# A change to a kernel

A Trainium2 kernel in raw Bass. Each change is traced through the code before it is run; then its result is given, and at the end why.

## The inputs

From the reference program:

~~~python
kernel_name = 'mk_xattn_ffn_d1_seqx_r4_236a9b'
_drawn_inputs = setup_inputs
def setup_inputs(seed: int=0):
    np.random.seed(seed)
    _w = jnp.asarray
    def _rec_inputs():
        import jax
        import jax.numpy as jnp
        _rk = jax.random.key(seed)
        x = -0.0002928 + 1 * jax.random.normal(jax.random.fold_in(_rk, 1), (2, 1024, 256), jnp.float32)
        _lenS = 1024 - jax.random.randint(jax.random.fold_in(_rk, 7), (2,), 0, max(1, 1024 // 4) + 1, jnp.int32)
        _lenS2 = 154 - jax.random.randint(jax.random.fold_in(_rk, 8), (2,), 0, max(1, 154 // 4) + 1, jnp.int32)
        _ctx_1024P = jax.random.normal(jax.random.fold_in(_rk, 11), (2, 16, 256), jnp.float32)
        _ctx_1024c = jax.random.dirichlet(jax.random.fold_in(_rk, 511), 0.3 * jnp.ones((16,), jnp.float32), (2, 154))
        _ctx_1024t = jnp.einsum('bsk,bkd->bsd', _ctx_1024c, _ctx_1024P)
        _ctx_1024t = _ctx_1024t * jax.lax.rsqrt(jnp.mean(jnp.square(_ctx_1024t)) + 1e-12) * 0.953939
        ctx_1024 = 0.000227908 + 0.99994 * (_ctx_1024t + 0.3 * jax.random.normal(jax.random.fold_in(_rk, 611), (2, 154, 256), jnp.float32))
        return (x, ctx_1024)
    x, ctx_1024 = _rec_inputs()
    def _L0_xattn_setup():
        import jax, jax.numpy as jnp
        import numpy as np
        HEADS = 16
        key = jax.random.key(seed)
        ks = jax.random.split(key, 6)
        b, n, m, dim = (2, 512, 128, 256)
        s = dim ** (-0.5)
        return {'x': jax.random.normal(ks[0], (b, n, dim), jnp.float32), 'mem': jax.random.normal(ks[1], (b, m, dim), jnp.float32), 'Wq': jax.random.normal(ks[2], (dim, dim), jnp.float32) * s, 'Wkv': jax.random.normal(ks[3], (dim, 2 * dim), jnp.float32) * s, 'Wout': jax.random.normal(ks[4], (dim, dim), jnp.float32) * s, 'bout': jnp.zeros((dim,), jnp.float32)}
    _L0_xattn_all = _L0_xattn_setup()
    _L0_xattn_in = {k: v for k, v in _L0_xattn_all.items() if k in ('Wq', 'Wkv', 'Wout', 'bout')}
    del _L0_xattn_all
    def _L0_ffn_setup():
        import jax, jax.numpy as jnp
        import numpy as np
        key = jax.random.key(seed)
        k0, k1, k2, k3 = jax.random.split(key, 4)
        B, S, D, F, E = (8, 512, 256, 512, 8)
        x = jax.random.normal(k0, (B, S, D), dtype=jnp.float32)
        Wg = jax.random.normal(k1, (D, E), dtype=jnp.float32) * 0.02
        W1 = jax.random.normal(k2, (E, D, F), dtype=jnp.float32) * 0.02
        W2 = jax.random.normal(k3, (E, F, D), dtype=jnp.float32) * 0.02
        return {'x': x, 'Wg': Wg, 'W1': W1, 'W2': W2}
    _L0_ffn_all = _L0_ffn_setup()
    _L0_ffn_in = {k: v for k, v in _L0_ffn_all.items() if k in ('Wg', 'W1', 'W2')}
    del _L0_ffn_all
    return {'x': x, 'ctx_1024': ctx_1024, 'L0_xattn_Wq': _L0_xattn_in['Wq'], 'L0_xattn_Wkv': _L0_xattn_in['Wkv'], 'L0_xattn_Wout': _L0_xattn_in['Wout'], 'L0_xattn_bout': _L0_xattn_in['bout'], 'L0_ffn_Wg': _L0_ffn_in['Wg'], 'L0_ffn_W1': _L0_ffn_in['W1'], 'L0_ffn_W2': _L0_ffn_in['W2']}
def setup_inputs(seed=0):
    import zlib
    import numpy as np
    out = dict(_drawn_inputs(seed))
    spreads = {'L0_xattn_bout': (0.0, 0.1)}
    factors = {'L0_ffn_Wg': 4.095, 'L0_ffn_W1': 3.907, 'L0_ffn_W2': 3.83}
    for name, (base, spread) in spreads.items():
        noise = np.random.default_rng([zlib.crc32(name.encode()), seed]).standard_normal(out[name].shape)
        drawn = base * np.exp(spread * noise) if base else spread * noise
        out[name] = jnp.asarray(drawn.astype(out[name].dtype))
    for name, factor in factors.items():
        out[name] = (out[name] * factor).astype(out[name].dtype)
    return out
~~~

## The kernel

This version passes the check below. Parts that the changes do not touch are left out, as marked.

~~~python
from contextlib import ExitStack
import concourse.bass as bass
from concourse import mybir
F32 = mybir.dt.float32
BF16 = mybir.dt.bfloat16
I32 = mybir.dt.int32
U32 = mybir.dt.uint32
ALU = mybir.AluOpType
ACT = mybir.ActivationFunctionType
AX = mybir.AxisListType
P = 128
NB = 2
S = 1024
M = 154
D = 256
KT = D // P
H = 16
HD = D // H
NG = 4
GH = H // NG
J = M + S
JT = -(-J // P)
JP = JT * P
QT = S // P
T = NB * S
TT = T // P
E = 8
F = 512
FT = F // P
CAP = T // E
NS = (T + E * (P - 1)) // P + 1
SCALE = float(HD) ** -0.5
EPS = 1e-5
NPROD = 6
QPART = [0, 0, 1, 1, 0, 2]
KPART = [0, 1, 0, 1, 2, 0]
LAG = 8
NPIECES = 3
XW = 2 * D
RING = 4
NS = -(-NS // RING) * RING
NS_MOST = (T // P + E // 2) // RING * RING
NOWHERE = 1 << 20
KROWS = NPROD * HD
SROWS = KROWS + 2
VC = 32
SAFE = 40.0
NEG = -1.0e30
def first_query(t):
    return max(0, t * P - M)
STEP_TILES = [[0], [1], [2], [3, 8, 9], [4, 7], [5, 6]]
assert sorted(sum(STEP_TILES, [])) == list(range(JT))
STEPS = []
# ... lines 54 to 60 left out
NSTEP = len(STEPS)
def max_pieces(qt):
    width, out = M + P * (qt + 1), []
    while width > 0:
        n = min(512, width)
        out.append((width - n, n))
        width -= n
    return out[::-1]
NPIECE = sum(len(max_pieces(qt)) for qt in range(QT))
def split_at_bank(c0, c1):
    out = []
    while c0 < c1:
        c = min(c1, (c0 // 512 + 1) * 512)
        out.append((c0, c))
        c0 = c
    return out
def halves(pieces):
    cut = min(range(1, len(pieces)), key=lambda i: abs(sum(p[2] - p[1] for p in pieces[:i]) - sum(p[2] - p[1] for p in pieces[i:])))
    return pieces[:cut], pieces[cut:]
VALUE_PIECES = [halves(sorted(((t, a, z, c0 - q0) for (t, q0, c0) in step for (a, z) in split_at_bank(q0, S)),
                              key=lambda p: -p[1])) for step in STEPS]
def xattn_ffn(nc, x, ctx, Wq, Wkv, Wout, bout, Wg, W1, W2, out, rows_d, qd, kd, force_shift=False):
    es = ExitStack()
    with es:
        def sb(name, shape, dt=F32):
            return es.enter_context(nc.sbuf_tensor(name, shape, dt))
        def sem(name):
            return es.enter_context(nc.semaphore(name))
# ... lines 89 to 92 left out
        VN = NB * JT * D
        v_all = wts[:, E * KT * F + E * FT * D - VN:].rearrange("p (b t n) -> p b t n", b=NB, t=JT)
        E_EARLY = (E * FT * D - VN) // (FT * D)
# ... lines 96 to 119 left out
        rows = flat[:, :].rearrange("p (t n) -> p t n", t=TT)
# ... lines 121 to 132 left out
        ident = sb("ident", [P, P])
# ... lines 134 to 138 left out
        before = sb("before", [P, P], BF16)
# ... lines 140 to 155 left out
        ps = es.enter_context(nc.psum_tensor("ps", [P, 4096], F32))
        def bank(i):
            return ps[:, 512 * i:512 * i + 512]
# ... lines 159 to 180 left out
        dve_step = sem("dve_step")
# ... lines 182 to 217 left out
        xn2_done = sem("xn2_done")
        xt2_ready = sem("xt2_ready")
        xt2_done = sem("xt2_done")
# ... lines 221 to 225 left out
        cnt_done = sem("cnt_done")
        tot_ready = sem("tot_ready")
        sel_done = sem("sel_done")
# ... lines 229 to 244 left out
        def jobs_of(b):
            jobs = [("t", b, q4, k) for q4 in range(2) for k in range(KT)] + [("c", b)]
            for m in range(KT):
                jobs += [("q", b, m, n0, 512) for n0 in range(0, S, 512)]
                jobs += [("k", b, m, n0, min(512, J - n0)) for n0 in range(0, J, 512)]
            return jobs + [("v", b, t) for t in range(0, JT, 2)]
        JOBS = jobs_of(0) + jobs_of(1)
        NBK = 7
        QK = [n for n, j in enumerate(JOBS) if j[0] in "qk"]
        TR = [n for n, j in enumerate(JOBS) if j[0] in "tc"]
        VJ = [n for n, j in enumerate(JOBS) if j[0] == "v"]
        PER_HALF = 5
        PER_B = PER_HALF * KT
        def stores(slot, n):
            return len([i for i in range(n) if i % NPIECES == slot])
        work_at = [0]
        def work(n):
            a = mid[:, work_at[0]:work_at[0] + n]
            work_at[0] += n
            assert work_at[0] <= NB * NG * S
            return a
# ... lines 266 to 274 left out
        xt2_sb = piece_f[:, 4 * D:6 * D].rearrange("p (a n) -> p a n", a=2)
        w1c_sb = [piece_f[:, i * KT * F:(i + 1) * KT * F] for i in range(2)]
        TE = TT * E
        route = [[v_st[i][:, :, :, :].rearrange("p t h c -> p (t h c)"), 0] for i in range(2)]
        def rwork(i, n):
            buf, at = route[i]
            route[i][1] += n
            assert route[i][1] <= JT * GH * VC
            return buf[:, at:at + n]
        r_probs = rwork(0, TE)
        r_max = rwork(0, TT)
        r_PT = rwork(0, P)
        r_junk = rwork(0, P)
        r_eq = rwork(0, P)
        r_sel = rwork(0, P)
# ... lines 290 to 295 left out
        r_exp = rwork(1, NS)
        r_i128 = rwork(1, 16)
        r_e8 = rwork(1, E)
        r_nt = rwork(1, E)
        r_end = rwork(1, E)
        r_pos = rwork(1, TT)
        r_any = rwork(1, TT)
        r_gate = rwork(1, TT)
        r_tx = rwork(1, NS * E)
        r_ge = [rwork(1, P) for _ in range(2)]
        r_hotb = rwork(1, TE // 2).bitcast(BF16)
        r_posi = sb("r_posi", [P, 2, TT], I32)
        r_posf = sb("r_posf", [P, 2, TT])
        tok1 = sb("tok1", [P, TT])
        slot_tok = sb("slot_tok", [P, NS], U32)
        slot_gate = sb("slot_gate", [P, NS])
        nowhere = sb("nowhere", [P, NS])
        more = sb("more", [P, 1], I32)
        take_ix = [sb(f"take_ix{i}", [P, 1], U32) for i in range(RING)]
        give_ix = [sb(f"give_ix{i}", [P, 1], U32) for i in range(RING)]
        zero1 = sb("zero1", [P, 1], U32)
        r_texp = sb("r_texp", [P, NS], I32)
        ROUNDS = 15
        jint = sb("jint", [P, 4], I32)
        digit = sb("digit", [P, ROUNDS, 4], I32)
        cand = sb("cand", [P, 4], I32)
        mstep = sb("mstep", [P, 1], I32)
        ndig = sb("ndig", [P, 4])
        cnt_b = sb("cnt_b", [P, 4], BF16)
        lim = sb("lim", [P, 2])
        warm = sb("warm", [1, 1])
        rec = sb("rec", [P, 2, H])
        tok = sb("tok", [P, TT], I32)
        slot_no = sb("slot_no", [P, NS], I32)
        blk = es.enter_context(nc.Block())
        @blk.sync
        def _(sp):
            xr = x.rearrange("b (t p) d -> p (b t) d", p=P)
            n = TT // 4
            for i in range(4):
                sp.dma_start(xres[:, i * n:(i + 1) * n, :], xr[:, i * n:(i + 1) * n, :]).then_inc(x_in[i], 16)
                if i == 1:
                    sp.dma_start(wq_sb[:, :, :], Wq.rearrange("(k p) n -> p k n", p=P)).then_inc(w_in, 16)
                    sp.dma_start(wkv_sb[:, :, :], Wkv.rearrange("(k p) n -> p k n", p=P)).then_inc(w_in, 16)
# ... lines 340 to 342 left out
            def store_pieces(i0, i1):
                for i in range(i0, i1):
                    kind, b, m, n0, w = JOBS[QK[i]]
                    sp.wait_ge(mid_done, i + 1)
                    sp.wait_ge(low_done, i + 1)
                    dst = (qd if kind == "q" else kd)[b, m, :, :, n0:n0 + w]
                    sp.dma_start(dst.rearrange("c p n -> p c n"), piece[:, i % NPIECES, :, 0:w]).then_inc(qk_out[i % NPIECES], 16)
            def stage(pa, b, m):
                for c in range(NPROD):
                    for st, src, part, w in ((q_st, qd, QPART, S), (k_st, kd, KPART, J)):
                        sp.dma_start(st[pa][HD * c:HD * c + HD, :, 0:w],
                                     src[bass.ds(b, 1), bass.ds(m, 1), part[c], GH * HD * pa:GH * HD * (pa + 1), :]
                                     .rearrange("b m (r d) n -> d (b m r) n", d=HD)).then_inc(qk_in[pa], 16)
# ... lines 356 to 370 left out
            def shift_rows(pa, g0):
                sp.wait_ge(flag_done, g0 // (2 * KT) + 1)
                fl = sp.value_load(flag[0:1, bass.ds(g0 // (2 * KT), 1)], min_val=0, max_val=1)
                with sp.If(fl > 0):
                    sp.wait_ge(shT_ask[pa], g0 // 2 + 1)
                    for r in range(GH):
                        sp.dma_start(q_st[pa][KROWS:SROWS, r, :], shiftT[2 * r:2 * r + 2, :]).then_inc(sh_in[pa], 16)
# ... lines 378 to 390 left out
            for c in range(TT // 4):
                sp.wait_ge(xn2_done, 4 * c + 4)
                sp.dma_start(rows_d.rearrange("(t p) n -> p t n", p=P)[:, 4 * c:4 * c + 4, :],
                             rows[:, 4 * c:4 * c + 4, :]).then_inc(rows_sent, 16)
            for u in range(RING):
                sp.wait_ge(sent[u], 16 * (NS_MOST // RING))
# ... lines 397 to 402 left out
        def _(pool):
            pool.dma_start(ctx_sb[:, :, 0, :], ctx[:, 0:P, :].rearrange("b p d -> p b d")).then_inc(ctx_in, 16)
            pool.dma_start(ctx_sb[0:M - P, :, 1, :], ctx[:, P:M, :].rearrange("b p d -> p b d")).then_inc(ctx_in, 16)
            nc.gpsimd.memset(ident[:, :], 0.0).then_inc(ident_made, 1)
            pool.wait_ge(ident_made, 1)
            nc.gpsimd.affine_select(out=ident[:, :], in_=ident[:, :], compare_op=ALU.not_equal, fill=1.0,
                                    base=0, pattern=[[-1, P]], channel_multiplier=1).then_inc(ident_made, 1)
            nc.gpsimd.iota(icol, pattern=[[1, P]], base=0, channel_multiplier=0).then_inc(iota_made, 1)
            nc.gpsimd.iota(irow[:, :], pattern=[[0, 1]], base=0, channel_multiplier=1).then_inc(iota_made, 1)
            nc.gpsimd.iota(jint[:, :], pattern=[[1, 4]], base=0, channel_multiplier=0).then_inc(iota_made, 1)
            nc.gpsimd.iota(tok[:, :], pattern=[[P, TT]], base=1, channel_multiplier=1).then_inc(iota_made, 1)
            nc.gpsimd.iota(slot_no[:, :], pattern=[[P, NS]], base=NOWHERE, channel_multiplier=1).then_inc(iota_made, 1)
# ... lines 415 to 439 left out
            def over_partitions(b):
                pool.wait_ge(bound_done, b + 1)
                nc.gpsimd.partition_all_reduce(ball[:, b:b + 1], bmax[:, b:b + 1], P, bass.bass_isa.ReduceOp.max).then_inc(all_max, 1)
            def load_v(pa, b, m):
                g = 2 * m + pa
                nc.gpsimd.tensor_copy(v_st[pa][:, :, :, 0:HD],
                                      v_all[:, bass.ds(b, 1), :, bass.ds(g * (GH * HD), GH * HD)]
                                      .rearrange("p b t (h c) -> p (b t) h c", h=GH)).then_inc(v_in, 1)
# ... lines 448 to 471 left out
            def take(u, k, at):
                nc.gpsimd.tensor_tensor(take_ix[u][:, :], slot_tok[:, bass.ds(k, 1)], zero1[:, :], ALU.add).then_inc(took, 1)
                pool.wait_ge(took, at)
                pool.sem_inc(index_there, 1)
                pool.indirect_dma_start(xs_sb[u], None, rows_d[:, :], bass.IndirectOffsetOnAxis(take_ix[u][:, :], 0),
                                        bounds_check=T - 1, oob_is_err=False).then_inc(xs_in[u], 16)
            out_rows = out.rearrange("b s d -> (b s) d")
            def give(u, k, at):
                pool.wait_ge(fy_done, k + 1 + 2)
                nc.gpsimd.tensor_tensor(give_ix[u][:, :], slot_tok[:, bass.ds(k, 1)], zero1[:, :], ALU.add).then_inc(took, 1)
                pool.wait_ge(took, at)
                pool.sem_inc(index_there, 1)
                pool.indirect_dma_start(out_rows, bass.IndirectOffsetOnAxis(give_ix[u][:, :], 0), y_sb[u], None,
                                        bounds_check=T - 1, oob_is_err=False).then_inc(sent[u], 16)
# ... lines 486 to 511 left out
        def _(act):
            def root(c):
                act.wait_ge(ve_done, c + 1)
                nc.scalar.activation(rstd[:, 4 * c:4 * c + 4], ve[:, 4 * c:4 * c + 4], ACT.Sqrt).then_inc(sqrt_done, 1)
# ... lines 516 to 518 left out
            for jn, job in enumerate(JOBS):
                act.wait_ge(proj_ready, jn + 1)
                bk, b = bank(jn % NBK), job[1]
                if job[0] == "t":
                    q4, k = job[2], job[3]
                    nc.scalar.copy(xcT[:, b, k, M + 512 * q4:M + 512 * q4 + 512], bk).then_inc(tr_done, 1)
                elif job[0] == "c":
                    nc.scalar.copy(xcT[:, b, :, 0:M], bk[:, 0:KT * M].rearrange("p (k n) -> p k n", k=KT)).then_inc(tr_done, 1)
                    if b == 0:
                        root(2)
                        root(3)
                elif job[0] == "v":
                    nc.scalar.copy(v_all[:, b, job[2]:job[2] + 2, :], bk.rearrange("p (t n) -> p t n", t=2)).then_inc(vcopy_done, 1)
                else:
                    w, sl = job[4], nqk % NPIECES
                    if nqk >= NPIECES:
                        act.wait_ge(qk_out[sl], 16 * (nqk // NPIECES))
                    nc.scalar.copy(piece[:, sl, 0, 0:w], bk[:, 0:w]).then_inc(hi_done, 1)
                    if nqk >= 2:
                        act.wait_ge(norm_ready, nqk - 1)
                    nc.scalar.activation(sq[:, nqk % 2, 0:w], bk[:, 0:w], ACT.Square).then_inc(sq_done, 1)
                    nqk += 1
            def exps(g0):
                for s in range(NSTEP):
                    c0 = STEPS[s][0][2]
                    c1 = STEPS[s][-1][2] + S - STEPS[s][-1][1]
                    for r in range(GH):
                        act.wait_ge(st_ready, (g0 * NSTEP + s) * GH + r + 1)
                        if r == 0:
                            act.wait_ge(pv_done, g0 * NSTEP + s + 1)
                        nc.scalar.activation(pbuf[:, s % 2, r, c0:c1], st_ps[r % 2][:, c0:c1], ACT.Exp,
                                             scale=SCALE).then_inc(exp_done, 1)
# ... lines 551 to 554 left out
            for t in range(TT + LAG + 1):
                if t >= 1 and t <= TT:
                    act.wait_ge(ont_ready, t)
                    if t >= 3:
                        act.wait_ge(wo_ready, t - 2)
                    nc.scalar.copy(onT_sb[:, (t - 1) % 2, :], bank(2 + (t - 1) % 2)[:, 0:D]).then_inc(ont_done, 1)
                if t >= 2 and (t - 2) % 4 == 3 and t - 2 < TT:
                    c = (t - 2) // 4
                    act.wait_ge(ve2_done, c + 1)
                    nc.scalar.activation(rstd[:, 4 * c:4 * c + 4], ve[:, 4 * c:4 * c + 4], ACT.Sqrt).then_inc(sqrt2_done, 1)
                u = t - LAG
                if 0 <= u < TT:
                    act.wait_ge(xt2_ready, u + 1)
                    if u >= 2:
                        act.wait_ge(lg_ready, u - 1)
                    nc.scalar.copy(xt2_sb[:, u % 2, :], bank(6)[:, 0:D]).then_inc(xt2_done, 1)
            act.wait_ge(lsub_done, 1)
            nc.scalar.activation(r_probs, r_probs, ACT.Exp).then_inc(lexp_done, 1)
            act.sem_inc(fx_done, 2)
            act.sem_inc(fg_done, 2)
            nc.scalar.activation(warm[:, :], rstd[0:1, 0:1], ACT.Gelu)
            act.wait_ge(texp_done, 2)
            act.wait_ge(w1_in, 16 * E)
            def ffn_w(pa, k):
                e = act.value_load(r_texp[0:1, bass.ds(k, 1)], min_val=0, max_val=E - 1)
                act.wait_ge(fh_ready, k + 1)
                nc.scalar.copy(w1c_sb[pa], w1_sb[:, bass.ds(e * (KT * F), KT * F)]).then_inc(fw_done, 1)
            def ffn_x(pa, k):
                act.wait_ge(fx_ready, k + 1)
                act.wait_ge(fh_ready, k + 1)
                nc.scalar.copy(xT_sb[pa], bank(pa)[:, 0:D]).then_inc(fx_done, 1)
            def ffn_h(pa, k):
                act.wait_ge(fh_ready, k + 1 + 2)
                act.wait_ge(fy_ready, k + 1)
                nc.scalar.activation(hT_sb[pa], bank(2 + pa), ACT.Gelu).then_inc(fg_done, 1)
            def tiles(k, last):
                for u in range(RING):
                    nxt = u < RING - 1 or not last
                    if nxt:
                        ffn_w((u + 1) % 2, k + u + 1)
                    ffn_h(u % 2, k + u)
                    if nxt:
                        ffn_x((u + 1) % 2, k + u + 1)
# ... lines 598 to 609 left out
        def _(pe):
# ... lines 611 to 614 left out
            def norms(i):
                w = JOBS[QK[i]][4]
                pe.wait_ge(sq_done, i + 1)
                if i >= 1:
                    pe.wait_ge(norm_done, i)
                nc.tensor.matmul(bank(7)[:, 0:w], heads[:, :], sq[:, i % 2, 0:w], start=True, stop=True).then_inc(norm_ready, 1)
            normed = 0
            for jn, job in enumerate(JOBS):
# ... lines 623 to 652 left out
                else:
                    m, n0, w = job[2:]
                    pe.wait_ge(w_in, 32)
                    pe.wait_ge(tr_done, len(TR) // 2 * (b + 1))
                    for k in range(KT):
                        w_ap = (wq_sb if job[0] == "q" else wkv_sb)[:, k, m * P:(m + 1) * P]
# ... lines 659 to 668 left out
            pe.wait_ge(lo_done, len(QK))
            pe.wait_ge(norm_done, len(QK))
            pe.wait_ge(low_done, len(QK))
            def scores(pa, s, r, g0):
                pe.wait_ge(exp_done, (g0 * NSTEP + s) * GH + r + 1)
                for (t, q0, c0) in STEPS[s]:
                    for (a, z) in split_at_bank(c0, c0 + S - q0):
                        last = nc.tensor.matmul(st_ps[r % 2][:, a:z], k_st[pa][:, r, t * P:(t + 1) * P],
                                                q_st[pa][:, r, q0 + a - c0:q0 + z - c0], start=True, stop=True)
                last.then_inc(st_ready, 1)
            def values(pa, s, g0, half):
                pieces = VALUE_PIECES[s][half]
                if s == 0:
# ... lines 682 to 693 left out
            def maxima(pa, g0):
# ... lines 695 to 714 left out
                pe.wait_ge(sh_in[pa], g0 // 2 * (16 * GH) + 16 * GH)
            def values_before(half, pa, s, g0, before_g):
                if s > 0:
                    values(pa, s - 1, g0, half)
                elif before_g is not None:
                    values(1 - pa, NSTEP - 1, before_g, half)
# ... lines 721 to 742 left out
            def rows_out(t):
                if t >= 2:
                    pe.wait_ge(on_done, t - 1)
                for g in range(NG):
                    last = nc.tensor.transpose(bank(t % 2)[:, g * P:(g + 1) * P],
                                               oT[:, t // QT, g, (t % QT) * P:(t % QT + 1) * P], ident[:, :])
                last.then_inc(ot_ready, 1)
            def back(t):
                pe.wait_ge(on_done, t + 1)
                if t >= 2:
                    pe.wait_ge(ont_done, t - 1)
                for k in range(KT):
                    last = nc.tensor.transpose(bank(2 + t % 2)[:, k * P:(k + 1) * P], on_sb[:, t % 2, k * P:(k + 1) * P], ident[:, :])
                last.then_inc(ont_ready, 1)
            def wout(t):
                pe.wait_ge(ont_done, t + 1)
                if t >= 2:
                    pe.wait_ge(x1_done, t - 1)
                for k in range(KT):
                    last = nc.tensor.matmul(bank(4 + t % 2)[:, 0:D], onT_sb[:, t % 2, k * P:(k + 1) * P], wout_sb[:, k, :],
                                            start=(k == 0), stop=(k == KT - 1))
                last.then_inc(wo_ready, 1)
            def xt2(t):
                pe.wait_ge(xn2_done, t + 1)
                if t >= 1:
                    pe.wait_ge(xt2_done, t)
                for k in range(KT):
                    last = nc.tensor.transpose(bank(6)[:, k * P:(k + 1) * P], rows[:, t, k * P:(k + 1) * P], ident[:, :])
                last.then_inc(xt2_ready, 1)
            def logits(t):
                pe.wait_ge(xt2_done, t + 1)
                for k in range(KT):
                    last = nc.tensor.matmul(bank(7)[:, t * E:(t + 1) * E], xt2_sb[:, t % 2, k * P:(k + 1) * P], wg_sb[:, k, :],
                                            start=(k == 0), stop=(k == KT - 1))
                last.then_inc(lg_ready, 1)
            for t in range(TT + LAG + 1):
                if t < TT:
                    rows_out(t)
                if 1 <= t <= TT:
                    back(t - 1)
                if 2 <= t <= TT + 1:
                    wout(t - 2)
                if 0 <= t - LAG - 1 < TT:
                    logits(t - LAG - 1)
                if 0 <= t - LAG < TT:
                    xt2(t - LAG)
            pe.wait_ge(probs_done, 1)
            nc.tensor.transpose(bank(0)[:, 0:P], r_probs, ident[:, :]).then_inc(pt_ready, 1)
            for i in range(ROUNDS):
                pe.wait_ge(cnt_done, i + 1)
                nc.tensor.matmul(bank(1)[:, 0:3], same_e[:, :], cnt_b[:, 0:3], start=True, stop=True).then_inc(tot_ready, 1)
            pe.wait_ge(cnt_done, ROUNDS + 1)
            nc.tensor.matmul(bank(1)[:, 0:1], same_e[:, :], cnt_b[:, 0:1], start=True, stop=True)
            nc.tensor.matmul(bank(2)[:, 0:1], prev_e[:, :], cnt_b[:, 1:2], start=True, stop=True).then_inc(tot_ready, 1)
            pe.wait_ge(sel_done, 1)
            nc.tensor.transpose(bank(0)[:, 0:P], r_sel, ident[:, :]).then_inc(selT_ready, 1)
            pe.wait_ge(hot_done, 1)
            nc.tensor.matmul(bank(1)[:, 0:TE], before[:, :], r_hotb, start=True, stop=True)
            nc.tensor.matmul(bank(2)[:, 0:TE], ones_b[:, :], r_hotb, start=True, stop=True).then_inc(rank_ready, 1)
            for t in range(TT):
                pe.wait_ge(tile_made, t + 1)
                last = nc.tensor.matmul(bank(3)[:, 0:2 * NS], in_tile[t % RING], hv[:, t, :, :].rearrange("p c n -> p (c n)"),
                                        start=(t == 0), stop=(t == TT - 1)).then_inc(slots_ready, 1)
            def ffn_xt(u, k, nth):
                pa = u % 2
                pe.wait_ge(xs_in[u], nth)
                pe.wait_ge(fx_done, k + 1)
                for kk in range(KT):
                    last = nc.tensor.transpose(bank(pa)[:, kk * P:(kk + 1) * P], xs_sb[u][:, kk * P:(kk + 1) * P], ident[:, :])
                last.then_inc(fx_ready, 1)
            def ffn_w1(pa, k):
                pe.wait_ge(fw_done, k + 1)
                pe.wait_ge(fx_done, k + 1 + 2)
                pe.wait_ge(fg_done, k + 1)
                for c in range(FT):
                    for kk in range(KT):
                        last = nc.tensor.matmul(bank(2 + pa)[:, c * P:(c + 1) * P],
                                                w1c_sb[pa][:, kk * F + c * P:kk * F + (c + 1) * P],
                                                xT_sb[pa][:, kk * P:(kk + 1) * P], start=(kk == 0), stop=(kk == KT - 1))
                last.then_inc(fh_ready, 1)
            def ffn_w2(pa, k):
                e = pe.value_load(r_texp[0:1, bass.ds(k, 1)], min_val=0, max_val=E - 1)
                pe.wait_ge(fg_done, k + 1 + 2)
                pe.wait_ge(fy_done, k + 1)
                for kk in range(FT):
                    last = nc.tensor.matmul(bank(6 + pa)[:, 0:D], hT_sb[pa][:, kk * P:(kk + 1) * P],
                                            w2_sb[:, bass.ds(e * (FT * D) + kk * D, D)], start=(kk == 0), stop=(kk == FT - 1))
                last.then_inc(fy_ready, 1)
            pe.wait_ge(w2_in, 16 * E)
            pe.wait_ge(texp_done, 2)
            def first(k, nth):
                ffn_xt(0, k, nth)
                ffn_w1(0, k)
                ffn_xt(1, k + 1, nth)
            def tiles(k, nth, last):
                for u in range(RING):
                    if u + 1 < RING or not last:
                        ffn_w1((u + 1) % 2, k + u + 1)
                    if u + 2 < RING or not last:
                        ffn_xt((u + 2) % RING, k + u + 2, nth if u + 2 < RING else nth + 16)
                    ffn_w2(u % 2, k + u)
# ... lines 844 to 853 left out
        def _(v):
            steps = [0]
            def seq(ins):
                steps[0] += 1
                ins.then_inc(dve_step, 1)
                v.wait_ge(dve_step, steps[0])
            v.sem_inc(o_free, 2)
            v.sem_inc(fy_done, 2)
# ... lines 862 to 864 left out
            def statistics(t, src):
                seq(nc.vector.bn_stats(stats[:, t, :], src))
                nc.vector.bn_aggr(mv[:, t, :], stats[:, t, :]).then_inc(dve_step, 1)
                steps[0] += 1
            def variances(c, done):
                v.wait_ge(dve_step, steps[0])
                nc.vector.tensor_scalar_add(ve[:, 4 * c:4 * c + 4], mv[:, 4 * c:4 * c + 4, 1], EPS).then_inc(done, 1)
            def normalise(c, rooted, src, dst, done):
                a, w = rstd[:, 4 * c:4 * c + 4], nt1[:, 4 * c:4 * c + 4]
                v.wait_ge(rooted, c + 1)
                seq(nc.vector.reciprocal(a, a))
                seq(nc.vector.tensor_tensor(w, a, a, ALU.mult))
                seq(nc.vector.tensor_tensor(w, w, ve[:, 4 * c:4 * c + 4], ALU.mult))
                seq(nc.vector.tensor_scalar(w, w, -0.5, 1.5, ALU.mult, ALU.add))
                seq(nc.vector.tensor_tensor(a, a, w, ALU.mult))
                for t in range(4 * c, 4 * c + 4):
                    nc.vector.tensor_scalar(dst(t), src(t), mv[:, t, 0:1], rstd[:, t:t + 1],
                                            ALU.subtract, ALU.mult).then_inc(done, 1)
            def stats_in(c):
                v.wait_ge(x_in[c], 16)
                for t in range(4 * c, 4 * c + 4):
                    nc.vector.bn_stats(stats[:, t, :], xres[:, t, :]).then_inc(dve_step, 1)
                    steps[0] += 1
                v.wait_ge(dve_step, steps[0])
                for t in range(4 * c, 4 * c + 4):
                    nc.vector.bn_aggr(mv[:, t, :], stats[:, t, :]).then_inc(dve_step, 1)
                    steps[0] += 1
                variances(c, ve_done)
            def rows_in(c):
                normalise(c, sqrt_done, lambda t: xres[:, t, :], lambda t: xn[:, t, :], xn_done)
# ... lines 895 to 899 left out
            def indices(op, val):
                if op is None:
                    seq(nc.vector.tensor_copy(fcol[:, :], icol))
                    seq(nc.vector.tensor_copy(frow[:, 0:1], irow[:, :]))
                else:
                    seq(nc.vector.tensor_scalar(ic2, icol, val, None, op))
                    seq(nc.vector.tensor_scalar(ir2[:, :], irow[:, :], val, None, op))
                    seq(nc.vector.tensor_copy(fcol[:, :], ic2))
                    seq(nc.vector.tensor_copy(frow[:, 0:1], ir2[:, :]))
            indices(ALU.logical_shift_right, 4)
            nc.vector.tensor_scalar(heads[:, :], fcol[:, :], frow[:, 0:1], None, ALU.is_equal).then_inc(heads_made, 1)
            v.wait_ge(heads_made, 1)
            stats_in(2)
            stats_in(3)
            def constants():
                v.wait_ge(ident_made, 2)
                nc.vector.tensor_copy(ident_b[:, :], ident[:, :]).then_inc(pad_done, 1)
                indices(ALU.bitwise_and, E - 1)
                seq(nc.vector.tensor_scalar(same_e[:, :], fcol[:, :], frow[:, 0:1], None, ALU.is_equal))
                indices(ALU.logical_shift_right, 3)
                seq(nc.vector.tensor_scalar(prev_e[:, :], fcol[:, :], frow[:, 0:1], None, ALU.is_gt))
                seq(nc.vector.tensor_tensor(prev_e[:, :], prev_e[:, :], same_e[:, :], ALU.mult))
                indices(None, 0)
                seq(nc.vector.tensor_scalar(before[:, :], fcol[:, :], frow[:, 0:1], None, ALU.is_gt))
                seq(nc.vector.tensor_scalar(seen[:, :], fcol[:, :], frow[:, 0:1], None, ALU.is_ge))
                seq(nc.vector.memset(ones_b[:, :], 1.0))
                for i in range(ROUNDS):
                    seq(nc.vector.tensor_scalar(digit[:, i, :], jint[:, :], 28 - 2 * i, None, ALU.logical_shift_left))
            def norm_max(i):
                v.wait_ge(norm_ready, i + 1)
                nc.vector.reduce_max(n2[:, i:i + 1], bank(7)[:, 0:JOBS[QK[i]][4]], AX.X).then_inc(norm_done, 1)
            def bound(b):
                v.wait_ge(norm_done, PER_B * (b + 1))
                for m in range(KT):
                    o = b * PER_B + m * PER_HALF
                    seq(nc.vector.reduce_max(bnd[:, 0:1], n2[:, o:o + 2], AX.X))
                    seq(nc.vector.reduce_max(bnd[:, 1:2], n2[:, o + 2:o + PER_HALF], AX.X))
                    seq(nc.vector.tensor_tensor(bnd[:, 2 + m:3 + m], bnd[:, 0:1], bnd[:, 1:2], ALU.mult))
                nc.vector.tensor_tensor(bmax[:, b:b + 1], bnd[:, 2:3], bnd[:, 3:4], ALU.max).then_inc(bound_done, 1)
            def set_flag(b):
                v.wait_ge(all_max, b + 1)
                limit = (SAFE / SCALE) ** 2 if not force_shift else -1.0
                nc.vector.tensor_scalar(flag[:, b:b + 1], ball[:, b:b + 1], limit, None, ALU.is_gt).then_inc(flag_done, 1)
            for i in range(len(QK)):
                if i == 1:
# ... lines 945 to 986 left out
            def masks(g0):
                for s in range(1, NSTEP):
                    for r in range(GH):
                        v.wait_ge(exp_done, (g0 * NSTEP + s) * GH + r + 1 + 2)
                        for (t, q0, c0) in STEPS[s]:
                            w = min(P, S - q0)
                            off = 0
                            if t == 1:
                                w, off = 2 * P - M, M - P
                            a = pbuf[:, s % 2, r, c0:c0 + w]
                            last = nc.vector.scalar_tensor_tensor(a, a, 3.0e38, seen[:, off:off + w], ALU.min, ALU.mult)
                        last.then_inc(mask_done, 1)
            def take_outputs(pa, g0):
                v.wait_ge(pv_done, g0 * NSTEP + NSTEP + 2)
                nc.vector.tensor_copy(
                    oT[:, bass.ds(g0 // (2 * KT), 1), bass.ds(g0 % (2 * KT), 1), :].rearrange("p b g n -> p (b g n)"),
                    o_ps[pa]).then_inc(o_free, 1)
            def group(pa, g0, before_g=None):
                fl = v.value_load(flag[0:1, bass.ds(g0 // (2 * KT), 1)], min_val=0, max_val=1)
                with v.If(fl > 0):
                    take_maxima(pa, g0)
                if before_g is not None:
                    take_outputs(1 - pa, before_g)
                masks(g0)
# ... lines 1011 to 1021 left out
            def normalise_heads(t):
                v.wait_ge(ot_ready, t + 1)
                src = bank(t % 2).rearrange("p (g c) -> p g c", c=32)
                if t >= 2:
                    v.wait_ge(ont_ready, t - 1)
                seq(nc.vector.reciprocal(rec[:, t % 2, :], src[:, :, HD]))
                nc.vector.tensor_tensor(on_sb[:, t % 2, :].rearrange("p (h c) -> p h c", c=HD), src[:, :, 0:HD],
                                        rec[:, t % 2, :, None].broadcast_to([P, H, HD]), ALU.mult).then_inc(on_done, 1)
            for t in range(TT + 2):
                if t < TT:
                    normalise_heads(t)
                u = t - 2
                if u >= 0:
                    v.wait_ge(wo_ready, u + 1)
                    nc.vector.tensor_tensor(rows[:, u, D:2 * D], xres[:, u, :], bank(4 + u % 2)[:, 0:D], ALU.add).then_inc(x1_done, 1)
                    v.wait_ge(x1_done, u + 1)
                    statistics(u, rows[:, u, D:2 * D])
# ... lines 1039 to 1054 left out
            pr = r_probs.rearrange("p (t e) -> p t e", e=E)
            seq(nc.vector.reduce_max(r_max, lg, AX.X))
            nc.vector.tensor_tensor(pr, lg, r_max[:, :, None].broadcast_to([P, TT, E]), ALU.subtract).then_inc(lsub_done, 1)
            v.wait_ge(lexp_done, 1)
            seq(nc.vector.reduce_sum(r_max, pr, AX.X))
            seq(nc.vector.reciprocal(r_max, r_max))
            nc.vector.tensor_tensor(pr, pr, r_max[:, :, None].broadcast_to([P, TT, E]), ALU.mult).then_inc(probs_done, 1)
            v.wait_ge(pt_ready, 1)
            seq(nc.vector.tensor_copy(r_PT, bank(0)[:, 0:P]))
            for i in range(ROUNDS):
                for j in range(1, 4):
                    last = nc.vector.tensor_scalar((r_ge + [r_junk])[j - 1], r_PT, cand[:, j:j + 1].bitcast(F32), 0.0, ALU.is_ge, ALU.add,
                                                   accum_out=cnt_b[:, j - 1:j])
                last.then_inc(cnt_done, 1)
                v.wait_ge(tot_ready, i + 1)
                seq(nc.vector.tensor_scalar(ndig[:, 0:3], bank(1)[:, 0:3], float(CAP) - 0.5, 0.0, ALU.is_ge, ALU.add,
                                            accum_out=ndig[:, 3:4]))
                seq(nc.vector.tensor_scalar(mstep[:, :], ndig[:, 3:4], float(1 << (28 - 2 * i)), None, ALU.mult))
                seq(nc.vector.tensor_tensor(cand[:, 0:1], cand[:, 0:1], mstep[:, :], ALU.bitwise_or))
                if i < ROUNDS - 1:
                    seq(nc.vector.tensor_tensor(cand[:, 1:4], digit[:, i + 1, 1:4], cand[:, 0:1].broadcast_to([P, 3]), ALU.bitwise_or))
            thr = cand[:, 0:1].bitcast(F32)
            seq(nc.vector.tensor_scalar(r_junk, r_PT, thr, 0.0, ALU.is_gt, ALU.add, accum_out=cnt_b[:, 0:1]))
            nc.vector.tensor_scalar(r_eq, r_PT, thr, 0.0, ALU.is_equal, ALU.add, accum_out=cnt_b[:, 1:2]).then_inc(cnt_done, 1)
            v.wait_ge(cnt_done, ROUNDS + 1)
            seq(nc.vector.tensor_tensor_scan(r_junk, r_one, r_eq, 0.0, ALU.mult, ALU.add))
            v.wait_ge(tot_ready, ROUNDS + 1)
            seq(nc.vector.tensor_copy(lim[:, 1:2], bank(2)[:, 0:1]))
            seq(nc.vector.tensor_scalar(lim[:, 0:1], bank(1)[:, 0:1], -1.0, float(CAP), ALU.mult, ALU.add))
            seq(nc.vector.tensor_tensor(lim[:, 0:1], lim[:, 0:1], lim[:, 1:2], ALU.subtract))
            seq(nc.vector.scalar_tensor_tensor(r_eq, r_junk, lim[:, 0:1], r_eq, ALU.is_le, ALU.mult))
            nc.vector.scalar_tensor_tensor(r_sel, r_PT, thr, r_eq, ALU.is_gt, ALU.add).then_inc(sel_done, 1)
            v.wait_ge(selT_ready, 1)
            t3 = r_tmp.rearrange("p (t e) -> p t e", e=E)
            h3 = r_hot.rearrange("p (t e) -> p t e", e=E)
            seq(nc.vector.tensor_copy(r_tmp, bank(0)[:, 0:P]))
            seq(nc.vector.reduce_max(r_any, t3, AX.X))
            seq(nc.vector.tensor_scalar(r_any, r_any, -1.0, 1.0, ALU.mult, ALU.add))
            seq(nc.vector.tensor_tensor(t3, t3, r_any[:, :, None].broadcast_to([P, TT, E]), ALU.add))
            seq(nc.vector.tensor_tensor(h3, t3, pr, ALU.mult))
            seq(nc.vector.scalar_tensor_tensor(r_hot, r_tmp, -1.0, r_hot, ALU.add, ALU.add))
# ... lines 1096 to 1128 left out
            for t in range(TT):
                if t >= RING:
                    v.wait_ge(slots_ready, t - RING + 1)
                nc.vector.tensor_scalar(in_tile[t % RING], fcol[:, :], r_posf[:, 0, t:t + 1], None, ALU.is_equal).then_inc(tile_made, 1)
            tx = r_tx.rearrange("p (j e) -> p j e", e=E)
            seq(nc.vector.tensor_tensor(tx, r_end[:, None, :].broadcast_to([P, NS, E]),
                                        fcol[:, 0:NS, None].broadcast_to([P, NS, E]), ALU.is_le))
            seq(nc.vector.reduce_sum(r_exp, tx, AX.X))
            nc.vector.tensor_scalar(r_texp[:, :], r_exp, float(E - 1), None, ALU.min).then_inc(texp_done, 1)
            nc.vector.tensor_scalar(more[:, :], r_end[:, E - 1:E], float(NS_MOST), None, ALU.is_gt).then_inc(texp_done, 1)
            v.wait_ge(slots_ready, TT)
            nc.vector.tensor_copy(slot_gate[:, :], bank(3)[:, NS:2 * NS]).then_inc(idx_done, 1)
            seq(nc.vector.scalar_tensor_tensor(nowhere[:, :], bank(3)[:, 0:NS], 0.0, nowhere[:, :], ALU.is_equal, ALU.mult))
            nc.vector.scalar_tensor_tensor(slot_tok[:, :], bank(3)[:, 0:NS], -1.0, nowhere[:, :], ALU.add, ALU.add).then_inc(idx_done, 1)
            def ffn_y(u, k, nth, left):
                v.wait_ge(fy_ready, k + 1 + 2)
                v.wait_ge(xs_in[u], nth)
                if left is not None:
                    v.wait_ge(sent[u], left)
                nc.vector.scalar_tensor_tensor(y_sb[u], bank(6 + u % 2)[:, 0:D], slot_gate[:, bass.ds(k, 1)], xs_sb[u][:, D:XW],
                                               ALU.mult, ALU.add).then_inc(fy_done, 1)
            for u in range(RING):
                ffn_y(u, u, 16, None)
# ... lines 1152 to 1160 left out
_INS = ["x", "ctx_1024", "L0_xattn_Wq", "L0_xattn_Wkv", "L0_xattn_Wout", "L0_xattn_bout",
        "L0_ffn_Wg", "L0_ffn_W1", "L0_ffn_W2"]
_OUTS = [((NB, S, D), "float32")]
_SCRATCH = [("token_rows", (T, XW), F32),
            ("q_cut", (NB, KT, 3, P, S), BF16),
            ("k_cut", (NB, KT, 3, P, J), BF16)]
def kernel(**inputs):
# ... lines 1168 to 1172 left out
    for name in _INS:
        a = _np.ascontiguousarray(inputs[name])
        arrays[f"in_{name}"] = a
        args.append(nc.dram_tensor(f"in_{name}", a.shape, mybir.dt.from_np(a.dtype), kind="ExternalInput").ap())
    for i, (shape, dtype) in enumerate(_OUTS):
        args.append(nc.dram_tensor(f"out_{i}", shape, mybir.dt.from_np(_np.dtype(dtype)), kind="ExternalOutput").ap())
    for name, shape, dtype in _SCRATCH:
        args.append(nc.dram_tensor(name, shape, dtype, kind="Internal").ap())
# ... lines 1181 to 1184 left out
~~~

## The check

Each version is built for the chip and then run in the instruction-level simulator with its race detector on. The run must end, and the outputs must be finite and agree with the reference within bounds. A version can fail by a data race, a semaphore race, a deadlock, NaN or inf, wrong values, a read of memory that it has not written, or a refusal by the build. The simulator fills memory that was never written with NaN and refuses most reads of bytes that still belong to an earlier tile. The race detector takes semaphore waits and drains, with what follows from them, as order. Queue order serves between TensorE's matmuls and transposes, except in the row-tile case below; on another engine it does not order a compute instruction's write after an earlier compute instruction's read, whatever the distance. It also counts as data races, when nothing orders them, two engines on one PSUM bank and 32-partition quadrant, reads included; two matmuls from different row tiles of one tiling mode into one bank and quadrant; and two Pool instructions in which different Q7 cores both read or both write the same 16 partitions, the cores being counted from each operand's start partition. A wait on an engine's compute instruction covers its earlier compute instructions. Most reads of SBUF or PSUM bytes last written under another tensor's name are refused, padding included.

## Change 1, to the kernel above

~~~diff
--- before.py
+++ after.py
@@ -5,6 +5,7 @@
 BF16 = mybir.dt.bfloat16
 I32 = mybir.dt.int32
 U32 = mybir.dt.uint32
+U16 = mybir.dt.uint16
 ALU = mybir.AluOpType
 ACT = mybir.ActivationFunctionType
 AX = mybir.AxisListType
@@ -34,7 +35,7 @@
 NPROD = 6
 QPART = [0, 0, 1, 1, 0, 2]
 KPART = [0, 1, 0, 1, 2, 0]
-LAG = 8
+LAG = 7
 NPIECES = 3
 XW = 2 * D
 RING = 4
@@ -302,7 +303,10 @@
         r_any = rwork(1, TT)
         r_gate = rwork(1, TT)
         r_tx = rwork(1, NS * E)
-        r_ge = [rwork(1, P) for _ in range(2)]
+        r_ge = [rwork(1, P // 2).bitcast(U16) for _ in range(3)]
+        r_key = [rwork(0, P // 2).bitcast(U16) for _ in range(2)]
+        r_low = rwork(1, P)
+        r_int = rwork(1, P).bitcast(I32)
         r_hotb = rwork(1, TE // 2).bitcast(BF16)
         r_posi = sb("r_posi", [P, 2, TT], I32)
         r_posf = sb("r_posf", [P, 2, TT])
@@ -315,11 +319,13 @@
         give_ix = [sb(f"give_ix{i}", [P, 1], U32) for i in range(RING)]
         zero1 = sb("zero1", [P, 1], U32)
         r_texp = sb("r_texp", [P, NS], I32)
-        ROUNDS = 15
+        LOW = 14
+        SHIFTS = [list(range(14, -1, -2)), list(range(LOW - 2, -1, -2))]
+        ROUNDS = len(SHIFTS[0]) + len(SHIFTS[1])
         jint = sb("jint", [P, 4], I32)
-        digit = sb("digit", [P, ROUNDS, 4], I32)
-        cand = sb("cand", [P, 4], I32)
-        mstep = sb("mstep", [P, 1], I32)
+        digit = sb("digit", [P, ROUNDS, 4])
+        cand = sb("cand", [P, 4])
+        nxt = sb("nxt", [P, 4])
         ndig = sb("ndig", [P, 4])
         cnt_b = sb("cnt_b", [P, 4], BF16)
         lim = sb("lim", [P, 2])
@@ -327,6 +333,8 @@
         rec = sb("rec", [P, 2, H])
         tok = sb("tok", [P, TT], I32)
         slot_no = sb("slot_no", [P, NS], I32)
+        def xt2_bank(t):
+            return 0 if t + LAG >= TT + 2 and t % 2 else 6
         blk = es.enter_context(nc.Block())
         @blk.sync
         def _(sp):
@@ -567,7 +575,7 @@
                     act.wait_ge(xt2_ready, u + 1)
                     if u >= 2:
                         act.wait_ge(lg_ready, u - 1)
-                    nc.scalar.copy(xt2_sb[:, u % 2, :], bank(6)[:, 0:D]).then_inc(xt2_done, 1)
+                    nc.scalar.copy(xt2_sb[:, u % 2, :], bank(xt2_bank(u))[:, 0:D]).then_inc(xt2_done, 1)
             act.wait_ge(lsub_done, 1)
             nc.scalar.activation(r_probs, r_probs, ACT.Exp).then_inc(lexp_done, 1)
             act.sem_inc(fx_done, 2)
@@ -764,10 +772,11 @@
                 last.then_inc(wo_ready, 1)
             def xt2(t):
                 pe.wait_ge(xn2_done, t + 1)
-                if t >= 1:
-                    pe.wait_ge(xt2_done, t)
+                same = [u for u in range(t) if xt2_bank(u) == xt2_bank(t)]
+                if same:
+                    pe.wait_ge(xt2_done, same[-1] + 1)
                 for k in range(KT):
-                    last = nc.tensor.transpose(bank(6)[:, k * P:(k + 1) * P], rows[:, t, k * P:(k + 1) * P], ident[:, :])
+                    last = nc.tensor.transpose(bank(xt2_bank(t))[:, k * P:(k + 1) * P], rows[:, t, k * P:(k + 1) * P], ident[:, :])
                 last.then_inc(xt2_ready, 1)
             def logits(t):
                 pe.wait_ge(xt2_done, t + 1)
@@ -782,10 +791,10 @@
                     back(t - 1)
                 if 2 <= t <= TT + 1:
                     wout(t - 2)
+                if 0 <= t - LAG < TT:
+                    xt2(t - LAG)
                 if 0 <= t - LAG - 1 < TT:
                     logits(t - LAG - 1)
-                if 0 <= t - LAG < TT:
-                    xt2(t - LAG)
             pe.wait_ge(probs_done, 1)
             nc.tensor.transpose(bank(0)[:, 0:P], r_probs, ident[:, :]).then_inc(pt_ready, 1)
             for i in range(ROUNDS):
@@ -923,8 +932,8 @@
                 seq(nc.vector.tensor_scalar(before[:, :], fcol[:, :], frow[:, 0:1], None, ALU.is_gt))
                 seq(nc.vector.tensor_scalar(seen[:, :], fcol[:, :], frow[:, 0:1], None, ALU.is_ge))
                 seq(nc.vector.memset(ones_b[:, :], 1.0))
-                for i in range(ROUNDS):
-                    seq(nc.vector.tensor_scalar(digit[:, i, :], jint[:, :], 28 - 2 * i, None, ALU.logical_shift_left))
+                for i, sh in enumerate(SHIFTS[0] + SHIFTS[1]):
+                    seq(nc.vector.tensor_scalar(digit[:, i, :], jint[:, :], float(1 << sh), None, ALU.mult))
             def norm_max(i):
                 v.wait_ge(norm_ready, i + 1)
                 nc.vector.reduce_max(n2[:, i:i + 1], bank(7)[:, 0:JOBS[QK[i]][4]], AX.X).then_inc(norm_done, 1)
@@ -1061,21 +1070,38 @@
             nc.vector.tensor_tensor(pr, pr, r_max[:, :, None].broadcast_to([P, TT, E]), ALU.mult).then_inc(probs_done, 1)
             v.wait_ge(pt_ready, 1)
             seq(nc.vector.tensor_copy(r_PT, bank(0)[:, 0:P]))
-            for i in range(ROUNDS):
-                for j in range(1, 4):
-                    last = nc.vector.tensor_scalar((r_ge + [r_junk])[j - 1], r_PT, cand[:, j:j + 1].bitcast(F32), 0.0, ALU.is_ge, ALU.add,
-                                                   accum_out=cnt_b[:, j - 1:j])
-                last.then_inc(cnt_done, 1)
-                v.wait_ge(tot_ready, i + 1)
-                seq(nc.vector.tensor_scalar(ndig[:, 0:3], bank(1)[:, 0:3], float(CAP) - 0.5, 0.0, ALU.is_ge, ALU.add,
-                                            accum_out=ndig[:, 3:4]))
-                seq(nc.vector.tensor_scalar(mstep[:, :], ndig[:, 3:4], float(1 << (28 - 2 * i)), None, ALU.mult))
-                seq(nc.vector.tensor_tensor(cand[:, 0:1], cand[:, 0:1], mstep[:, :], ALU.bitwise_or))
-                if i < ROUNDS - 1:
-                    seq(nc.vector.tensor_tensor(cand[:, 1:4], digit[:, i + 1, 1:4], cand[:, 0:1].broadcast_to([P, 3]), ALU.bitwise_or))
-            thr = cand[:, 0:1].bitcast(F32)
-            seq(nc.vector.tensor_scalar(r_junk, r_PT, thr, 0.0, ALU.is_gt, ALU.add, accum_out=cnt_b[:, 0:1]))
-            nc.vector.tensor_scalar(r_eq, r_PT, thr, 0.0, ALU.is_equal, ALU.add, accum_out=cnt_b[:, 1:2]).then_inc(cnt_done, 1)
+            bits = r_PT.bitcast(I32)
+            seq(nc.vector.tensor_scalar(r_int, bits, LOW, None, ALU.logical_shift_right))
+            seq(nc.vector.tensor_copy(r_key[0], r_int))
+            i = 0
+            for half, shifts in enumerate(SHIFTS):
+                if half == 1:
+                    seq(nc.vector.scalar_tensor_tensor(r_eq, r_key[0], cand[:, 0:1], r_low, ALU.is_equal, ALU.mult))
+                    seq(nc.vector.tensor_scalar(r_sel, r_key[0], cand[:, 0:1], float((1 << LOW) + 1), ALU.is_gt, ALU.mult))
+                    seq(nc.vector.tensor_tensor(r_key[1], r_sel, r_eq, ALU.add))
+                    seq(nc.vector.tensor_scalar(cand[:, :], digit[:, i, :], 1.0, None, ALU.add))
+                for n, sh in enumerate(shifts):
+                    for j in range(1, 4):
+                        last = nc.vector.tensor_scalar(r_ge[j - 1], r_key[half], cand[:, j:j + 1], 0.0, ALU.is_ge, ALU.add,
+                                                       accum_out=cnt_b[:, j - 1:j])
+                    last.then_inc(cnt_done, 1)
+                    if i == 0:
+                        seq(nc.vector.tensor_scalar(r_int, bits, (1 << LOW) - 1, None, ALU.bitwise_and))
+                        seq(nc.vector.tensor_scalar(r_low, r_int, 1.0, None, ALU.add))
+                    more_bits = n + 1 < len(shifts)
+                    if more_bits:
+                        nc.vector.tensor_scalar(nxt[:, :], digit[:, i + 1, :], cand[:, 0:1], None, ALU.add).then_inc(dve_step, 1)
+                        steps[0] += 1
+                    v.wait_ge(tot_ready, i + 1)
+                    seq(nc.vector.tensor_scalar(ndig[:, 0:3], bank(1)[:, 0:3], float(CAP) - 0.5, 0.0, ALU.is_ge, ALU.add,
+                                                accum_out=ndig[:, 3:4]))
+                    c = 4 if more_bits else 1
+                    seq(nc.vector.scalar_tensor_tensor(cand[:, 0:c], ndig[:, 3:4].broadcast_to([P, c]), float(1 << sh),
+                                                       (nxt if more_bits else cand)[:, 0:c], ALU.mult, ALU.add))
+                    i += 1
+            thr = cand[:, 0:1]
+            seq(nc.vector.tensor_scalar(r_junk, r_key[1], thr, 0.0, ALU.is_gt, ALU.add, accum_out=cnt_b[:, 0:1]))
+            nc.vector.tensor_scalar(r_eq, r_key[1], thr, 0.0, ALU.is_equal, ALU.add, accum_out=cnt_b[:, 1:2]).then_inc(cnt_done, 1)
             v.wait_ge(cnt_done, ROUNDS + 1)
             seq(nc.vector.tensor_tensor_scan(r_junk, r_one, r_eq, 0.0, ALU.mult, ALU.add))
             v.wait_ge(tot_ready, ROUNDS + 1)
@@ -1083,7 +1109,7 @@
             seq(nc.vector.tensor_scalar(lim[:, 0:1], bank(1)[:, 0:1], -1.0, float(CAP), ALU.mult, ALU.add))
             seq(nc.vector.tensor_tensor(lim[:, 0:1], lim[:, 0:1], lim[:, 1:2], ALU.subtract))
             seq(nc.vector.scalar_tensor_tensor(r_eq, r_junk, lim[:, 0:1], r_eq, ALU.is_le, ALU.mult))
-            nc.vector.scalar_tensor_tensor(r_sel, r_PT, thr, r_eq, ALU.is_gt, ALU.add).then_inc(sel_done, 1)
+            nc.vector.scalar_tensor_tensor(r_sel, r_key[1], thr, r_eq, ALU.is_gt, ALU.add).then_inc(sel_done, 1)
             v.wait_ge(selT_ready, 1)
             t3 = r_tmp.rearrange("p (t e) -> p t e", e=E)
             h3 = r_hot.rearrange("p (t e) -> p t e", e=E)
~~~

### Trace

1. Hunks in order.
- `U16` added.
- `LAG` 8 to 7: PE and ACT loops over `range(TT + LAG + 1)`, now 24 trips.
- `r_ge` becomes three U16 views in route 1; new `r_key` (two U16 views, route 0), `r_low`, `r_int` (route 1).
- `LOW`, `SHIFTS`; `ROUNDS` = 8 + 7 = 15; `digit`, `cand` become F32; `mstep` replaced by `nxt`.
- `xt2_bank(t)`: PSUM bank 0 or 6.
- ACT copy into `xt2_sb` reads `bank(xt2_bank(u))`.
- PE `xt2`: new `xt2_done` wait value, new target bank.
- PE loop: `xt2` now issued before `logits`.
- `digit` made by a multiply.
- Search rewritten on `r_key`; semaphores `cnt_done`, `tot_ready`, `dve_step`.
- `r_sel` reads `r_key[1]`.

2. Banks. TT = 16, so t + 7 >= 18 means t >= 11. Tiles 11, 13, 15 use bank 0; all others bank 6. Waits on `xt2_done`: t=1 needs 1, t=10 needs 10, t=11 none, t=12 needs 11 (same[-1] = 10), t=13 needs 12, t=14 needs 13, t=15 needs 14. Each value is the ACT copy that last read that bank, so reuse inside `xt2` is ordered.

3. Is bank 0 free when `xt2(11)` writes it with no `xt2_done` wait? Its last user is `rows_out(14)`, read by DVE in `normalise_heads(14)`, which ends with `on_done` = 15. `back(14)` at trip 15 holds `pe.wait_ge(on_done, t + 1)` = 15, and `xt2(11)` is at trip 18. Closed. The later `transpose(bank(0)[:, 0:P], r_probs, ...)` follows `logits(15)`, whose `pe.wait_ge(xt2_done, t + 1)` = 16 covers the last ACT read of bank 0.

4. Does LAG = 7 close a cycle? `xt2(u)` sits at PE trip u+7 and needs `xn2_done` >= u+1. The caller of `normalise` for `xn2_done` is left out (lines 1039 to 1054). The printed chain for chunk c: `variances` needs `statistics(4c+3)`, at DVE trip 4c+5, which needs `wout(4c+3)` at PE trip 4c+5. ACT takes the root at trip 4c+5 (`(t - 2) % 4 == 3`). `xt2(4c)` is at PE trip 4c+7. Before DVE trip 4c+7 ends, DVE needs `rows_out(4c+7)` and `wout(4c+5)`, both issued in PE trip 4c+7 ahead of `xt2(4c)`. So a `normalise(c)` anywhere up to the end of DVE trip 4c+7 is safe; in trip 4c+8 it would wait on `rows_out(4c+8)` behind `xt2(4c)`. The root is ready two trips earlier, so the printed lines show slack and no cycle.

5. The swap. At trip t PE issues `xt2(t-7)`, waiting `xt2_done` >= t-7 at most, then `logits(t-8)`. ACT copy u waits `xt2_ready` >= u+1 and `lg_ready` >= u-1. Copy u-1 needs `logits(u-3)`, issued at PE trip u+5, before `xt2(u)` at trip u+7. ACT trip u+7 first waits `ont_ready` >= u+7 from `back(u+6)`, in the same PE trip ahead of `xt2(u)`. No cycle. Slot `u % 2` of `xt2_sb` is rewritten after `logits(u-2)` gives `lg_ready` = u-1. Ordered.

6. Space. `route` limit is JT·GH·VC = 10·4·32 = 1280 words. NS = (2048 + 1016)//128 + 1 = 24. Printed route 1 after the change: 24+16+8+8+8+16+16+16+192 = 304, `r_ge` 192, `r_low` 128, `r_int` 128, `r_hotb` 64: 816. Route 0: 128+16+4·128 = 656, plus 128 = 784. Lines 290 to 295 are left out and hold at least `r_one`, `r_tmp`, `r_hot`. Route 0 has 496 words left and route 1 has 464, each enough for those three at 128 words; the total cannot be formed.

7. First reads of new names. `r_int` is written by the shift before the copy to `r_key[0]`, each under `seq`. The second write of `r_int` (i = 0) follows that copy's `seq` wait. `r_low` is written at i = 0 and read at half 1. `nxt` is written before `cand` reads it: its `dve_step` increment is counted in `steps`, and the `seq` after the `ndig` instruction waits for both. `cand` is read in round 0 before any printed write, declared I32 before and F32 now; its initialisation is left out. A copy from `digit[:, 0, :]` gives 0, 16384, 32768, 49152 in F32, which is what round 0 needs. `digit` reads `jint` (I32) into F32; products stay far below 2^24.

8. Same-engine order in the rounds. The three compares write separate `r_ge` views and `cnt_b` columns. Round i+1 writes them again after `seq` waits on later DVE instructions, which cover the earlier ones. The write of `cand` follows the `ndig` wait, which covers the compares and the `nxt` instruction that read it. `nxt` in round i+1 follows the `seq` on `cand`. `cnt_b` is rewritten after `tot_ready` >= i+1. PE rewrites bank 1 after `cnt_done` >= i+2, incremented after the `ndig` read completed. With c = 1 the last round reads and writes `cand[:, 0:1]` in place, exact overlap. `cnt_done` reaches 15 in the rounds and 16 after; ROUNDS is unchanged for PE. `r_junk`, `r_eq`, `r_sel` writes are each behind a `seq`.

9. Values, half 0. Probabilities are at most 1.0, bits at most 0x3F800000; shifted by 14 this is at most 0xFE00 = 65024, which fits U16. Shifts 14, 12, ..., 0 give eight base-4 digits, 16 bits. Round 0 compares with 16384·j; `ndig[:, 3:4]` = d; `cand` = d·16384 + `digit[:, 1, :]` + old `cand[:, 0]`, since `nxt` carries the base. The largest candidate is 65535. Round 7 updates column 0 only, giving the top key K of the 256th largest value.

10. Values, half 1. `r_key[1]` is 16385 above K, low+1 in 1..16384 at K, 0 below; the order of the floats is kept. i = 8 here, so `cand` = `digit[:, 8, :]` + 1 = 1, 4097, 8193, 12289. Shifts 12..0 span 1 to 1 + 16383 = 16384. Fewer than 256 values lie above K and at least 256 at or above, so the threshold lies in 1..16384. `is_gt` and `is_equal` on `r_key[1]` then select the same elements as the old float compares. `cand[:, 0:1]` is read as K under `seq` before it is overwritten.

11. Operand legality. New forms: U16 input with an F32 pointer scalar, U16 output with a BF16 `accum_out`, I32 to U16 copy, I32 input with an F32 add. The Trainium skill, "DVE: scalar operands, raw-bit mode, write accounting and state across instructions", states that the ALU is fp32 and that accumulator reads reject int32 tensors; here no accumulating instruction has an int32 operand. About uint16 in such an instruction the Trainium skill does not say. Outputs 0 or 1 fit U16, and counts up to 128 are exact in BF16. The bit operations keep I32 in and out. All operands are SBUF from partition 0, 4-byte aligned.

12. Weighing. No printed line shows a race, a cycle or a wrong threshold. Open points rest on unseen lines or the builder: the place of `normalise` under LAG = 7, the start value of `cand`, the `route` assert, and U16 with `accum_out`. The riskiest new access is `xt2(11)` writing bank 0 without its own wait, closed by `pe.wait_ge(on_done, t + 1)` in `back(14)`. The version is expected to pass; a build refusal is the next most likely result.

Verdict before the run: it passes the check (chance of passing: 66 in 100).

### Result

The version passed the check.

## Why change 1 passed

A near version failed with a data race:

~~~text
PsumBankConflict: PSUM bank conflict (core 0): PE WRITE(ps) and the earlier Activation READ(ps) both use PSUM bank 6, partitions 0-31, and nothing orders them: the earlier instruction is Activation instruction #266 and engine PE is only synchronized with Activation instructions through #265.
Prior Instruction I-1319 : ACT TensorCopy wait:S[xt2_ready]>=1 out=[dt.float32@piece_set+1024:[[2304, 128], [1, 256]]] in=[dt.float32@ps_set+3072:[[4096, 128], [1, 256]]]  update:S[xt2_done]++1
[cut]
~~~

From that version to this one:

~~~diff
--- before.py
+++ after.py
@@ -334,4 +334,6 @@
         tok = sb("tok", [P, TT], I32)
         slot_no = sb("slot_no", [P, NS], I32)
+        def xt2_bank(t):
+            return 0 if t + LAG >= TT + 2 and t % 2 else 6
         blk = es.enter_context(nc.Block())
         @blk.sync
@@ -574,5 +576,5 @@
                     if u >= 2:
                         act.wait_ge(lg_ready, u - 1)
-                    nc.scalar.copy(xt2_sb[:, u % 2, :], bank(6)[:, u % 2 * D:u % 2 * D + D]).then_inc(xt2_done, 1)
+                    nc.scalar.copy(xt2_sb[:, u % 2, :], bank(xt2_bank(u))[:, 0:D]).then_inc(xt2_done, 1)
             act.wait_ge(lsub_done, 1)
             nc.scalar.activation(r_probs, r_probs, ACT.Exp).then_inc(lexp_done, 1)
@@ -771,8 +773,9 @@
             def xt2(t):
                 pe.wait_ge(xn2_done, t + 1)
-                if t >= 2:
-                    pe.wait_ge(xt2_done, t - 1)
+                same = [u for u in range(t) if xt2_bank(u) == xt2_bank(t)]
+                if same:
+                    pe.wait_ge(xt2_done, same[-1] + 1)
                 for k in range(KT):
-                    last = nc.tensor.transpose(bank(6)[:, t % 2 * D + k * P:t % 2 * D + (k + 1) * P], rows[:, t, k * P:(k + 1) * P], ident[:, :])
+                    last = nc.tensor.transpose(bank(xt2_bank(t))[:, k * P:(k + 1) * P], rows[:, t, k * P:(k + 1) * P], ident[:, :])
                 last.then_inc(xt2_ready, 1)
             def logits(t):
~~~

The riskiest place is the PSUM target of `xt2`, now issued before `logits`. In the starting kernel `logits(t-1)` came first and waited for `xt2_done` >= t. After the swap only the wait inside `xt2`, or a different bank, keeps the transpose of tile t away from ACT's copy of tile t-1.

The rule comes from the Trainium skill, "PSUM — Partial Sum Buffer": two engines on one bank and 32-partition quadrant collide even at disjoint columns. The message applies the same rule.

The near version split bank 6 by column (`t % 2 * D`) and waited only `if t >= 2`. So `xt2(1)`, the one later PE write into bank 6 that is issued before `logits(0)` waits for `xt2_done` >= 1, had no wait on the copy with `wait:S[xt2_ready]>=1`, which reads `ps_set+3072`; 3072 = 512 · 6, the start of bank 6.

This version waits with `pe.wait_ge(xt2_done, same[-1] + 1)`, the last copy out of the same bank: 1 for tile 1, 11 for tile 12. Tiles 11, 13 and 15 go to bank 0. Tile 11 has no such wait, but at PE trip 18 it follows `back(14)` at trip 15, whose `pe.wait_ge(on_done, t + 1)` = 15 covers the reads of bank 0 by `normalise_heads(14)`. The simulator pass does not show how the chip treats U16 operands with `accum_out`: not run.

The trace in hindsight. The last sentence of step 11 is false: `accum_out=cnt_b[:, j - 1:j]` at j = 2 is a BF16 column 2 bytes into `cnt_b`, aligned to its element size but not to 4 bytes, and the `ndig` instruction reads `bank(1)[:, 0:3]`, which is PSUM. The build accepted both, as in the starting kernel. Steps 2 and 3 decided it: they listed the per-bank `xt2_done` values and closed bank 0 through `back(14)`. Step 4 rested on the left-out caller of `normalise`, step 6 on left-out `rwork` lines, step 7 on a guess at the start value of `cand`, and step 11 on a point it left open. The result settles these for the build and the simulator: no cycle at LAG = 7, both `route` asserts hold, outputs within bounds, U16 with `accum_out` accepted. The trace named no second fault.

To carry over. When a change moves a PE write ahead of the instruction that carried a wait, or shares a PSUM bank between tiles, check for every tile that the write waits for the last other-engine read of that bank and quadrant. Disjoint columns of one bank do not separate two engines.
